# Retention, cross-attention and mixture-of-experts block over a resident activation tensor

A Trainium2 kernel in raw Bass, and a series of changes to it. Each change is traced through the code, then its result is given.

The activations of all 8 batches stay in `x_all`, and `retention`, `cross_attention` and `feed_forward` work on them in turn. In `cross_attention` the tensor engine walks batches, four head groups and 13 key chunks, writing scores to PSUM banks 0 to 3, weighted values to bank `PV`, and planned side work (`STREAM` items) to three rotating work banks. The scalar engine takes the exponentials, evacuates `PV` once per group and drains the items of `BY_ACT`; VectorE drains the maxima, normalisations and output projections. GpSimd splits the next batch's queries and keys, held in the four slots of `rest`, into two parts, and the sync engine spills and reloads them through DRAM. Counting semaphores such as `filled`, `drained_a`, `drained_v`, `split_done`, `exp_done`, `pv_used` and `pv_evac` order the engines.

## The inputs

The reference program's inputs, by name, type and shape:

~~~text
x: float32 [8, 512, 256]
ctx_1024: float32 [8, 1601, 256]
L0_attn_past_kv: float32 [16, 16, 16]
L0_attn_W_qkv: float32 [256, 768]
L0_attn_gn_weight: float32 [16]
L0_attn_gn_bias: float32 [16]
L0_xattn_Wq: float32 [256, 256]
L0_xattn_bq: float32 [256]
L0_xattn_Wk: float32 [256, 256]
L0_xattn_bk: float32 [256]
L0_xattn_Wv: float32 [256, 256]
L0_xattn_bv: float32 [256]
L0_xattn_Wo: float32 [256, 256]
L0_xattn_bo: float32 [256]
L0_ffn_gate_w: float32 [8, 256]
L0_ffn_lb_bias: float32 [8]
L0_ffn_expert_gate_w: float32 [8, 128, 256]
L0_ffn_expert_up_w: float32 [8, 128, 256]
L0_ffn_expert_down_w: float32 [8, 256, 128]
L0_ffn_shared_gate_w: float32 [256, 256]
L0_ffn_shared_up_w: float32 [256, 256]
L0_ffn_shared_down_w: float32 [256, 256]
~~~

## The kernel

This version passes the check below. Parts that the changes do not touch are left out, as marked.

~~~python
from contextlib import ExitStack
import numpy as np
import concourse.bass as bass
from concourse import mybir
F32 = mybir.dt.float32
BF16 = mybir.dt.bfloat16
F32R = mybir.dt.float32r
ALU = mybir.AluOpType
ACT = mybir.ActivationFunctionType
AX = mybir.AxisListType
P = 128
B, T, D, H = 8, 512, 256, 16
HD = D // H
TT = T // P
KT = D // P
HT = P // HD
NT = B * TT
S = 1601
SC = -(-S // P)
EPS = 1e-5
def widths(total, step):
    return [min(step, total - i) for i in range(0, total, step)]
R_BANKS = 6
SPLIT_PASSES = ((1, 0), (0, 1), (0, 0))
Y_BANKS = (7, 6)
R_ITEMS = 36
R_LINKS = 19
def retention(nc, x_all, ln2, io, cross_inputs):
    with ExitStack() as ctx:
        def sb(name, shape, dt=F32):
            return ctx.enter_context(nc.sbuf_tensor(name, shape, dt))
        def sem(name):
            return ctx.enter_context(nc.semaphore(name))
        ps = ctx.enter_context(nc.psum_tensor("r_ps", [P, 8, 512], F32))
# ... lines 35 to 85 left out
        NCONST = 10
        block = ctx.enter_context(nc.Block())
        @block.sync
        def _(sp):
            sp.dma_start(x_all[:, 0:TT, :], io["x"][0].rearrange("(n p) d -> p n d", p=P)).then_inc(x_loaded, 16)
            sp.dma_start(ident[:], io["ident"]).then_inc(ident_loaded, 16)
            sp.dma_start(wqkv[:], io["wqkv"].rearrange("(k p) n -> p k n", p=P)).then_inc(rw_loaded, 16)
            for t, name in ((kscale, "kscale"), (qdecay, "qdecay"), (headmask, "headmask"),
                            (blockmask, "blockmask"), (chunkdecay, "chunkdecay"), (meanw, "meanw"),
                            (decay, "decay"), (past, "past"), (gw, "gw"), (gb, "gb")):
                sp.dma_start(t[:], io[name]).then_inc(consts, 16)
            for b in range(1, B):
                sp.wait_ge(x_loaded, 16 * b)
                sp.dma_start(x_all[:, b * TT:(b + 1) * TT, :],
                             io["x"][b].rearrange("(n p) d -> p n d", p=P)).then_inc(x_loaded, 16)
            cross_inputs.load(sp, io)
        @block.tensor
        def _(pe):
# ... lines 104 to 131 left out
            def batch(b, last=False):
# ... lines 133 to 135 left out
                def bank():
# ... lines 137 to 139 left out
                    return (KT + k[0] - 1) % R_BANKS
                pe.wait_ge(drained, start if first else start - 1)
                for part in range(2):
                    if part and not first:
                        stats(b - 1)
                    for f in range(KT):
                        product(ps[:, bank(), :],
                                lambda l, kk: w_parts[l][:, kk, part * D + f * P:part * D + (f + 1) * P],
                                lambda r, kk: xnT[r][:, kk, :]).then_inc(filled, 1)
                for c in range(TT):
                    o = bank()
# ... lines 151 to 218 left out
        def _(act):
            def root(n):
                act.wait_ge(var_ready, n)
                nc.scalar.activation(std[:], var[:], ACT.Sqrt).then_inc(std_ready, 1)
            def widen(b, f):
                act.wait_ge(drained, KT + b * R_ITEMS + (f + 1))
                for h in range(HT):
                    ins = nc.scalar.activation(qwide[:, f, h, :], qT[:, f, :], ACT.Copy, scale=headmask[:, h:h + 1])
                    ins.then_inc(q_wide, 1)
            act.wait_ge(rw_loaded, 16)
            nc.scalar.activation(w_parts[0][:], wqkv[:], ACT.Copy).then_inc(rw_rounded, 1)
            root(1)
            act.wait_ge(consts, 16 * NCONST)
            widen(0, 0)
            widen(0, 1)
            root(2)
            with act.Fori(1, B - 1) as b:
                widen(b, 0)
                root(3 * b)
                widen(b, 1)
                root(3 * b + 1)
                root(3 * b + 2)
            widen(B - 1, 0)
            root(3 * B - 3)
            widen(B - 1, 1)
            root(3 * B - 2)
            root(3 * B - 1)
            root(3 * B)
        @block.gpsimd
        def _(pool):
            nc.gpsimd.memset(vz[:], 0.0).then_inc(vz_zero, 1)
            pool.wait_ge(rw_rounded, 1)
            nc.gpsimd.tensor_tensor(w_parts[1][:], wqkv[:], w_parts[0][:], ALU.subtract).then_inc(rw_split, 1)
            pool.wait_ge(consts, 16 * NCONST)
            def decay_q(b):
                pool.wait_ge(drained, KT + b * R_ITEMS + KT)
                qd = qdecay[:].unsqueeze(2).broadcast_to([P, KT, TT, P])
                nc.gpsimd.tensor_tensor(qg[:].rearrange("p k (c t) -> p k c t", c=TT),
                                        qT[:].rearrange("p k (c t) -> p k c t", c=TT), qd,
                                        ALU.mult).then_inc(q_decayed, 1)
            def group_norm(b):
                pool.wait_ge(affine_ready, b + 1)
                nc.gpsimd.tensor_tensor(pool_carrier[:], ga[:], gbm[:], ALU.add)
                for f in range(KT):
                    nc.gpsimd.tensor_scalar(y[:, f, :], rT[:, f, :], ga[:, f:f + 1], gbm[:, f:f + 1],
                                            ALU.mult, ALU.add).then_inc(y_ready, 1)
            decay_q(0)
            with pool.Fori(1, B) as b:
                decay_q(b)
                group_norm(b - 1)
            group_norm(B - 1)
# ... lines 270 to 291 left out
            def normalise(b, n):
                dve.wait_ge(std_ready, n)
                link(nc.vector.reciprocal(rstd[:], std[:]))
                for t in range(TT):
                    ins = nc.vector.tensor_scalar(xn[:, t, :], x_all[:, bass.ds(b * TT + t, 1), :].rearrange("p o d -> p (o d)"),
                                                  lmv[:, t, 0:1], rstd[:, t:t + 1], ALU.subtract, ALU.mult)
                ins.then_inc(xn_ready, 1)
# ... lines 299 to 431 left out
G = 4
GH = H // G
KPARTS = [1, 0, 0]
QPARTS = [0, 1, 0]
NB = len(KPARTS)
XR = NB * HD
MR = 2
ROWS = 64
PAIRS = GH // 2
FULL = S // 512
TAIL_AT = FULL * 512 - 1
TAIL = S - TAIL_AT
W_BANKS = 3
PIECE = 256
K_COLS = [(i * PIECE, w) for i, w in enumerate(widths(S, PIECE))]
Q_COLS = [(i * PIECE, w) for i, w in enumerate(widths(T, PIECE))]
NQ, NK = len(Q_COLS), len(K_COLS)
SPLITS = KT * NQ + KT * NK
WHOLE = 4
AHEAD = 4
NORM_CHUNK, SHIFT_CHUNK = 2, SC - 3
NEGM_AT = 320
BY_ACT = ("xnT", "q", "k", "v", "shift", "oT")
def maxima_items(g):
    out = []
    for pair in range(PAIRS):
        out += [("max", g, pair, half, t, i) for t in range(TT) for i in range(FULL) for half in range(2)]
        out += [("tails", g, pair, half) for half in range(2)]
    return out
def q_pieces():
    return [("q", f, i) for f in range(KT) for i in range(NQ)]
def k_pieces(f):
    return [("k", f, i) for i in range(NK)]
def v_pieces():
    return [("v", c) for c in range(SC)]
def pieces_of(prev, following):
    at = [[[] for _ in range(SC)] for _ in range(G)]
    def spread(g, chunks, items):
        for c, item in zip(chunks, items):
            at[g][c].append(item)
    others = [c for c in range(SC) if c not in (NORM_CHUNK, SHIFT_CHUNK)]
    if prev:
        spread(0, (NORM_CHUNK, 4, 5, 7, 8), [("norm", G - 1), ("oT", 0), ("oT", 1), ("wo", 0), ("wo", 1)])
    for g in range(1, G):
        at[g][NORM_CHUNK].append(("norm", g - 1))
    for g in range(G):
        if g < G - 1 or following:
            at[g][SHIFT_CHUNK].append(("shift", (g + 1) % G))
    if following:
        q, k, v = q_pieces(), [k_pieces(f) for f in range(KT)], v_pieces()
        spread(0, (6, 9, 11, 12), [v[0], ("xnT", 0), ("xnT", 1), q[0]])
        spread(1, others, q[1:4] + k[0] + v[1:2])
        spread(2, others, k[1] + v[2:6])
        spread(3, others, v[6:13])
    return at
def work_of(prev, following):
    first = [[[] for _ in range(SC)] for _ in range(G)]
    second = [[[] for _ in range(SC)] for _ in range(G)]
    early = 2 * 2 * AHEAD
    for g in range(G):
        if g < G - 1 or following:
            todo = maxima_items((g + 1) % G)
            if prev or g:
                todo = todo[early:]
            for c in range(SC - AHEAD):
                n = 2 * -(-len(todo) // (2 * (SC - AHEAD - c)))
                first[g][c] += todo[0:2]
                second[g][c] += todo[2:n]
                todo = todo[n:]
            assert not todo
        if g < G - 2 or following:
            todo = maxima_items((g + 2) % G)[:early]
            for c in range(SC - AHEAD, SC):
                first[g][c] += todo[0:2]
                second[g][c] += todo[2:4]
                todo = todo[4:]
    pieces = pieces_of(prev, following)
    return [[(first[g][c], second[g][c], pieces[g][c]) for c in range(SC)] for g in range(G)]
def order(plan):
    return [item for group in plan for chunk in group for part in chunk for item in part]
def prologue_items():
    out = [("xnT", f) for f in range(KT)] + q_pieces() + k_pieces(0) + v_pieces()
    todo, late = maxima_items(0), k_pieces(1)
    while todo:
# ... lines 516 to 520 left out
PLANS = [work_of(b > 0, b < B - 1) for b in range(B)]
PROLOGUE = prologue_items()
END = [("norm", G - 1), ("oT", 0), ("oT", 1), ("wo", 0), ("wo", 1)]
ITEMS = [PROLOGUE] + [order(plan) for plan in PLANS] + [END]
STREAM = [item for items in ITEMS for item in items]
STARTS = [sum(len(items) for items in ITEMS[:n]) for n in range(len(ITEMS))]
S_ITEMS = 2 * SC * G
LEADER, TRAILER = -1, B
# ... lines 529 to 532 left out
NTH = [nth_drain(n) for n in range(len(STREAM))]
def done(b, item):
    return NTH[index_of(b, item)]
class CrossInputs:
    def __init__(self, nc, ctx):
        def sb(name, shape):
            return ctx.enter_context(nc.sbuf_tensor(name, shape, F32))
        def sem(name):
            return ctx.enter_context(nc.semaphore(name))
# ... lines 542 to 555 left out
def cross_attention(nc, x_all, ln2, io, given):
    with ExitStack() as ctx:
        def sb(name, shape, dt=F32):
            return ctx.enter_context(nc.sbuf_tensor(name, shape, dt))
        def sem(name):
            return ctx.enter_context(nc.semaphore(name))
        ps = ctx.enter_context(nc.psum_tensor("x_ps", [P, 8, 512], F32))
        PV, WORK = 4, 5
# ... lines 564 to 586 left out
        k_dram = nc.dram_tensor("k_parts", [B, KT, 2, P, S], F32, kind="Internal").ap()
        q_dram = nc.dram_tensor("q_parts", [B, KT, 2, P, T], F32, kind="Internal").ap()
        pv_zeroed, identr_ready, ones_loaded = sem("pv_zeroed"), sem("identr_ready"), sem("ones_loaded")
        ones_set, zero_set, vst_set = sem("ones_set"), sem("zero_set"), sem("vst_set")
        filled, drained_v, drained_a = sem("w_filled"), sem("w_drained_v"), sem("w_drained_a")
        s_filled, exp_done, pv_used = sem("s_filled"), sem("exp_done"), sem("pv_used")
# ... lines 593 to 599 left out
        NCONST = 9
        MLOADS = 16 * GH
        KQ = 16 * 2 * NB * 2
        def split(engine, ops, dst, n, count, w):
            engine.wait_ge(drained_a, count)
            whole = rest[:, n % WHOLE, 0:w]
            ops.tensor_tensor(dst(0), whole, zero[:].broadcast_to([P, w]), ALU.add).then_inc(split_step, 1)
            engine.wait_ge(split_step, n + 1)
            ops.tensor_tensor(dst(1), whole, dst(0), ALU.subtract).then_inc(split_done, 1)
            engine.wait_ge(split_done, n + 1)
        def split_q(engine, ops, b, f, i, count):
            if b:
                engine.wait_ge(q_spilled, b * 16)
            c, w = Q_COLS[i]
            split(engine, ops, lambda j: qp[:, f, j, c:c + w], b * SPLITS + f * NQ + i, count, w)
        def split_k(engine, ops, b, f, i, count):
            c, w = K_COLS[i]
            if f:
                engine.wait_ge(k_spilled[0], b * 16 + 16)
            elif b:
                engine.wait_ge(k_spilled[1], b * 16)
            else:
                engine.wait_ge(ones_loaded, 16 * 2 * G)
            split(engine, ops, lambda j: kp[:, j, c:c + w], b * SPLITS + KT * NQ + f * NK + i, count, w)
        block = ctx.enter_context(nc.Block())
        @block.sync
        def _(sp):
            def spill_q(b):
                sp.wait_ge(split_done, b * SPLITS + KT * NQ)
                sp.dma_start(q_dram[b].rearrange("k j p t -> p (k j) t"),
                             qp[:].bitcast(F32).rearrange("p k j t -> p (k j) t")).then_inc(q_spilled, 16)
            def spill_k(b, f):
                sp.wait_ge(split_done, b * SPLITS + KT * NQ + (f + 1) * NK)
                sp.dma_start(k_dram[b, f].rearrange("j p t -> p j t"), kp[:].bitcast(F32)).then_inc(k_spilled[f], 16)
            def load_group(b, g):
                f, lo = g // 2, (g % 2) * GH * HD
                if lo == 0:
                    sp.wait_ge(k_spilled[f], b * 16 + 16)
                    if f == 0:
                        sp.wait_ge(q_spilled, b * 16 + 16)
                for dst, src, parts in ((qst[g], q_dram, QPARTS), (kst[g], k_dram, KPARTS)):
                    for half in range(2):
                        for n, part in enumerate(parts):
                            at = half * ROWS + n * HD
                            rows = src[b, f, part, lo:lo + GH * HD, :].rearrange("(j h d) c -> h d j c", h=2, d=HD)
                            sp.dma_start(dst[at:at + HD, :, :].bitcast(F32), rows[half]).then_inc(kq_loaded[g], 16)
            def attended(b, g):
                sp.wait_ge(s_filled, b * S_ITEMS + (g + 1) * 2 * SC)
            def load_shift(g, count):
                sp.wait_ge(drained_a, count)
                for j in range(GH):
                    at = (j % 2) * ROWS + XR
                    sp.dma_start(qst[g][at:at + MR, j // 2, :].bitcast(F32),
                                 mrows[j * MR:(j + 1) * MR, :].bitcast(F32)).then_inc(m_loaded, 16)
            sp.wait_ge(ones_set, 1)
            for g in range(G):
                for half in range(2):
                    at = half * ROWS + XR
                    sp.dma_start(kst[g][at:at + MR, :, :].bitcast(F32), ones[:].bitcast(F32)).then_inc(ones_loaded, 16)
            spill_q(0)
            for f in range(KT):
                spill_k(0, f)
                load_group(0, 2 * f)
                load_group(0, 2 * f + 1)
            load_shift(0, done(LEADER, ("shift", 0)))
            for b in range(B):
                following = b < B - 1
                if following:
                    sp.wait_ge(drained_a, done(b - 1, ("v", SC - 1)))
                    if b == 0:
# ... lines 670 to 674 left out
                for g in range(G):
                    if following and g > 1:
                        attended(b, g - 1)
                        load_group(b + 1, g - 1)
                    if g < G - 1 or following:
                        load_shift((g + 1) % G, done(b, ("shift", (g + 1) % G)))
                    if following and g == 1:
                        spill_q(b + 1)
                        spill_k(b + 1, 0)
                        load_group(b + 1, 0)
                    if following and g == 2:
                        spill_k(b + 1, 1)
        @block.tensor
        def _(pe):
# ... lines 689 to 693 left out
            def fill(b, n, g=0):
                item = STREAM[n]
                kind = item[0]
                if n >= W_BANKS:
                    pe.wait_ge(drained_a if STREAM[n - W_BANKS][0] in BY_ACT else drained_v, NTH[n - W_BANKS])
                o = ps[:, WORK + n % W_BANKS, :]
                if kind == "xnT":
# ... lines 701 to 703 left out
                elif kind == "q":
                    _, f, i = item
                    pe.wait_ge(drained_a, done(b, ("xnT", 1)))
                    c, w = Q_COLS[i]
                    for kk in range(KT):
# ... lines 709 to 724 left out
                elif kind == "max":
                    _, mg, pair, half, t, i = item
                    if (pair, half, t, i) == (0, 0, 0, 0):
                        pe.wait_ge(kq_loaded[mg], KQ * (1 if b < 0 else b + 1 + (mg <= g)))
                    rows = slice(half * ROWS, half * ROWS + XR)
                    m = pe.matmul(o, qst[mg][rows, pair, t * P:(t + 1) * P], kst[mg][rows, pair, i * 512:(i + 1) * 512],
# ... lines 731 to 740 left out
                elif kind == "shift":
                    pe.wait_ge(drained_v, done(b, ("tails", item[1], PAIRS - 1, 1)))
                    pe.wait_ge(identr_ready, 1)
                    for t in range(TT):
# ... lines 745 to 750 left out
                elif kind == "oT":
                    pe.wait_ge(drained_v, done(b, ("norm", G - 1)))
                    for t in range(TT):
                        m = pe.transpose(o[:, t * P:(t + 1) * P], o_all[:, t, item[1] * P:(item[1] + 1) * P],
                                         ident[:])
                elif kind == "wo":
                    pe.wait_ge(drained_a, done(b, ("oT", 1)))
                    for half in range(2):
                        t = 2 * item[1] + half
# ... lines 760 to 762 left out
                m.then_inc(filled, 1)
            def values(b, g, q):
                if q == 0:
                    if b or g:
                        pe.wait_ge(pv_evac, b * G + g)
                    else:
                        pe.wait_ge(pv_zeroed, 1)
                    pe.wait_ge(v_ready, b * 2 * G + 2 * (g + 1))
                pe.wait_ge(exp_done, b * S_ITEMS + (g * 2 * SC + 2 * (q + 1)))
                w = min(P, S - q * P)
                for j in range(GH):
                    slot = (g * 2 * SC + 2 * q + j // 2) % 4
                    m = pe.matmul(ps[32 * j:32 * j + HD + 1, PV, :], vst[g][0:w, q, j, :],
                                  probs[0:w, slot, j % 2, :], start=q == 0, stop=q == SC - 1)
                m.then_inc(pv_used, 1)
            def scores(b, g, c, pair):
# ... lines 779 to 782 left out
                for h in (1, 0):
                    rows = slice(h * ROWS, h * ROWS + XR + MR)
                    m = pe.matmul(ps[0:w, 2 * (n % 2) + h, :], kst[g][rows, pair, c * P:c * P + w],
                                  qst[g][rows, pair, :], start=True, stop=True)
                m.then_inc(s_filled, 1)
            for n in range(len(PROLOGUE)):
                fill(LEADER, n)
            pe.wait_ge(ones_loaded, 16 * 2 * G)
            n = len(PROLOGUE)
            for b in range(B):
                for g in range(G):
                    pe.wait_ge(m_loaded, MLOADS * (b * G + g + 1))
                    for c in range(SC):
                        *woven, pieces = PLANS[b][g][c]
                        for pair in range(2):
                            some = woven[pair]
                            ahead = len(some) - 1 if some and all(item[0] == "max" for item in some) else 0
                            for i in range(ahead):
                                fill(b, n + i, g)
                            scores(b, g, c, pair)
                            for i in range(ahead, len(some)):
                                fill(b, n + i, g)
                            n += len(some)
                        for i in range(len(pieces)):
                            fill(b, n + i, g)
                        n += len(pieces)
                        if c:
                            values(b, g, c - 1)
                        elif b or g:
                            values(b - (g == 0), (g - 1) % G, SC - 1)
            values(B - 1, G - 1, SC - 1)
            pe.wait_ge(pv_evac, B * G)
            for n in range(STARTS[-1], len(STREAM)):
                fill(TRAILER, n)
        @block.scalar
        def _(act):
            def drain(b, n, g=0):
                item = STREAM[n]
                kind = item[0]
                o = ps[:, WORK + n % W_BANKS, :]
                if kind == "q":
                    _, f, i = item
                    keep_whole(o, bq[:, f:f + 1], (b + 1) * SPLITS + f * NQ + i, Q_COLS[i][1], n)
                elif kind == "k":
                    _, f, i = item
                    keep_whole(o, bk[:, f:f + 1], (b + 1) * SPLITS + KT * NQ + f * NK + i, K_COLS[i][1], n)
                elif kind == "v":
                    c = item[1]
                    w = min(P, S - c * P)
                    if c == 0 and b >= 0:
                        act.wait_ge(v_ready, (b + 1) * 2 * G)
                    act.wait_ge(filled, n + 1)
                    nc.scalar.activation(v_all[0:w, c, :], o[0:w, 0:D], ACT.Copy).then_inc(drained_a, 1)
                elif kind == "xnT":
                    if b > 0:
                        act.wait_ge(drained_v, done(b, ("wo", 1)))
                    act.wait_ge(filled, n + 1)
                    nc.scalar.activation(xnT[:, item[1], :], o, ACT.Copy).then_inc(drained_a, 1)
                elif kind == "oT":
                    act.wait_ge(filled, n + 1)
                    nc.scalar.activation(oT[:, item[1], :], o, ACT.Copy).then_inc(drained_a, 1)
                elif kind == "shift":
                    if b >= 0:
                        act.wait_ge(m_loaded, (b * G + g + 1) * MLOADS)
                    act.wait_ge(filled, n + 1)
                    nc.scalar.activation(mrows[:], o[0:GH * MR, :], ACT.Copy).then_inc(drained_a, 1)
            def keep_whole(o, bias, i, w, n):
                if i >= WHOLE:
# ... lines 851 to 853 left out
            def evacuate(group):
                act.wait_ge(pv_used, group * SC)
                nc.scalar.activation(ou[:], ps[:, PV, :], ACT.Copy).then_inc(pv_evac, 1)
            act.wait_ge(consts, 16 * NCONST)
            for n in range(len(PROLOGUE)):
                if STREAM[n][0] in BY_ACT:
                    drain(LEADER, n)
            n = len(PROLOGUE)
            for b in range(B):
                for g in range(G):
                    for c in range(SC):
                        w = min(P, S - c * P)
                        for pair in range(2):
                            s = b * S_ITEMS + g * 2 * SC + 2 * c + pair
                            act.wait_ge(s_filled, s + 1)
                            if s >= 4:
                                act.wait_ge(pv_used, s // 2 - 1)
                            nc.scalar.activation(probs[0:w, s % 4, :, :], ps[0:w, 2 * (s % 2):2 * (s % 2) + 2, :],
                                                 ACT.Exp, scale=HD ** -0.5).then_inc(exp_done, 1)
                            if c == 1 and pair == 0 and (b or g):
                                if b and g == 0:
                                    act.wait_ge(drained_v, done(b - 1, ("norm", G - 2)))
                                elif b and g == 1:
                                    act.wait_ge(drained_v, done(b, ("norm", G - 1)))
                                elif g >= 2:
                                    act.wait_ge(drained_v, done(b, ("norm", g - 2)))
                                evacuate(b * G + g)
                        for item in [item for part in PLANS[b][g][c] for item in part]:
                            if item[0] in BY_ACT:
                                drain(b, n, g)
                            n += 1
            act.wait_ge(drained_v, done(B - 1, ("norm", G - 2)))
            evacuate(B * G)
            for n in range(STARTS[-1], len(STREAM)):
                if STREAM[n][0] in BY_ACT:
                    drain(TRAILER, n)
        @block.gpsimd
        def _(pool):
            nc.gpsimd.memset(zero[:], 0.0).then_inc(zero_set, 1)
            nc.gpsimd.memset(ones[:].bitcast(F32), 1.0).then_inc(ones_set, 1)
            for g in range(G):
                nc.gpsimd.memset(vst[g][:], 1.0).then_inc(vst_set, 1)
            def place_v(g):
                for rows, lo, hi in ((P, 0, SC - 1), (S - (SC - 1) * P, SC - 1, SC)):
                    cols = slice(g * GH * HD, (g + 1) * GH * HD)
                    nc.gpsimd.tensor_tensor(
                        vst[g][0:rows, lo:hi, :, 0:HD],
                        v_all[0:rows, lo:hi, cols].rearrange("p c (j d) -> p c j d", d=HD),
                        bv[0:rows, cols].rearrange("p (j d) -> p j d", d=HD).unsqueeze(1).broadcast_to(
                            [rows, hi - lo, GH, HD]), ALU.add).then_inc(v_ready, 1)
            def add_bias(b):
                pool.wait_ge(xn_ready, b + 1)
                xb = x_all[:, b * TT:(b + 1) * TT, :]
                nc.gpsimd.tensor_tensor(xb, xb, bo[:].unsqueeze(1).broadcast_to([P, TT, D]), ALU.add).then_inc(biased, 1)
            pool.wait_ge(zero_set, 1)
            pool.wait_ge(vst_set, G)
# ... lines 910 to 914 left out
            for b in range(B):
# ... lines 916 to 918 left out
                if b < B - 1:
                    for item in q_pieces() + k_pieces(0) + k_pieces(1):
                        if item[0] == "q":
                            split_q(pool, nc.gpsimd, b + 1, item[1], item[2], done(b, item))
                        else:
                            split_k(pool, nc.gpsimd, b + 1, item[1], item[2], done(b, item))
                    add_bias(b + 1)
                    pool.wait_ge(drained_a, done(b, ("v", SC - 1)))
# ... lines 927 to 930 left out
        def _(dve):
# ... lines 932 to 936 left out
            def normalise(b):
                for t in range(TT):
                    row = b * TT + t
                    ins = nc.vector.tensor_scalar(xn[:, t, :], x_all[:, row, :], ln2[:, row, 0:1], ln2[:, row, 1:2],
                                                  ALU.subtract, ALU.mult)
                ins.then_inc(xn_ready, 1)
            def drain(b, n, g=0):
                item = STREAM[n]
                kind = item[0]
                o = ps[:, WORK + n % W_BANKS, :]
                dve.wait_ge(filled, n + 1)
                if kind == "max":
                    _, _, pair, half, t, i = item
                    nc.vector.tensor_reduce(out=mx[:, 2 * pair + half, t, i:i + 1], in_=o, axis=AX.X,
                                            op=ALU.max).then_inc(drained_v, 1)
                elif kind == "tails":
                    _, _, pair, half = item
                    ins = nc.vector.tensor_reduce(out=mx[:, 2 * pair + half, :, FULL],
                                                  in_=o[:, 0:TT * TAIL].rearrange("p (t c) -> p t c", t=TT),
                                                  axis=AX.X, op=ALU.max)
                    if (pair, half) == (PAIRS - 1, 1):
                        shift_of(ins, o, b, g)
                    else:
                        ins.then_inc(drained_v, 1)
                elif kind == "norm":
                    lo = item[1] * GH * HD
                    if item[1] == 0 and b < B - 1:
                        dve.wait_ge(drained_a, done(b, ("xnT", 1)))
                    o4 = o.rearrange("p (t j e) -> p t j e", t=TT, j=GH)
                    link(nc.vector.reciprocal(rden[:], o4[:, :, :, HD]))
                    nc.vector.tensor_tensor(
                        o_all[:, :, lo:lo + GH * HD].rearrange("p t (j d) -> p t j d", d=HD),
                        o4[:, :, :, 0:HD], rden[:].unsqueeze(3).broadcast_to([P, TT, GH, HD]),
                        ALU.mult).then_inc(drained_v, 1)
                elif kind == "wo":
                    row = (b - 1) * TT + 2 * item[1]
                    dve.wait_ge(biased, b)
                    xb = x_all[:, row:row + 2, :]
                    nc.vector.tensor_tensor(xb, xb, o.rearrange("p (n d) -> p n d", n=2), ALU.add).then_inc(drained_v, 1)
            def shift_of(last, o, b, g):
# ... lines 977 to 980 left out
                if b >= 0:
                    dve.wait_ge(drained_a, done(b - 1, ("shift", 0)) if g == 0 else done(b, ("shift", g)))
                link(nc.vector.tensor_copy(mparts[:, :, :, 0], negm))
                nc.vector.tensor_tensor(mparts[:, :, :, 1], negm, mparts[:, :, :, 0],
                                        ALU.subtract).then_inc(drained_v, 1)
            dve.wait_ge(consts, 16 * NCONST)
            normalise(0)
            nc.vector.memset(ps[:, PV, :], 0.0).then_inc(pv_zeroed, 1)
            nc.vector.tensor_copy(identr[:], ident[:]).then_inc(identr_ready, 1)
            dve.wait_ge(zero_set, 1)
            for n, item in enumerate(PROLOGUE):
                if item[0] == "q":
                    split_q(dve, nc.vector, 0, item[1], item[2], NTH[n])
                elif item[0] == "k":
                    split_k(dve, nc.vector, 0, item[1], item[2], NTH[n])
                elif item[0] not in BY_ACT:
                    drain(LEADER, n)
            n = len(PROLOGUE)
            for b in range(B):
                for g in range(G):
                    for c in range(SC):
                        if g == 0 and c == 7 and b < B - 1:
                            dve.wait_ge(drained_a, done(b, ("oT", 1)) if b else done(LEADER, ("xnT", 1)))
                            normalise(b + 1)
                        for item in [item for part in PLANS[b][g][c] for item in part]:
                            if item[0] not in BY_ACT:
                                drain(b, n, g)
                            n += 1
            for n in range(STARTS[-1], len(STREAM)):
                if STREAM[n][0] not in BY_ACT:
                    drain(TRAILER, n)
E = 8
TOPK = 2
SH = 2
HID = E + SH
NG = NT // TT
UNCHOSEN = -1e30
LEAD = 2
SHARED = SH * NG
def feed_forward(nc, x_all, io, out):
    with ExitStack() as ctx:
        def sb(name, shape, dt=F32):
            return ctx.enter_context(nc.sbuf_tensor(name, shape, dt))
        def sem(name):
            return ctx.enter_context(nc.semaphore(name))
        def parts(name, shape):
            return [sb(name + part, shape, F32R) for part in ("_rounded", "_rest")]
        ps = ctx.enter_context(nc.psum_tensor("f_ps", [P, 8, 512], F32))
        GATE, UP, DOWN, MISC = 0, 2, 4, 6
        ident = sb("f_ident", [P, P])
        identb = sb("f_identb", [P, P], BF16)
        ones = sb("f_ones", [P, P])
        pickb = sb("f_pickb", [P, E * P], BF16)
        gate_w = sb("f_gate_w", [P, KT, E])
# ... lines 1035 to 1074 left out
        NCONST = 6
        ROOTS = (slice(0, TT), slice(TT, NT))
        S_SPLITS = 3
        def shared_parts(part):
            return (wg[part][:, :, E * P:], wu[part][:, :, E * P:], wd[part][:, E:, :])
        def routed(w):
            return w[:, :, 0:E * P]
        block = ctx.enter_context(nc.Block())
        @block.sync
        def _(sp):
            sp.dma_start(ident[:], io["ident"]).then_inc(consts, 16)
            sp.dma_start(gate_w[:], io["gate_w"].rearrange("(k p) n -> p k n", p=P)).then_inc(consts, 16)
            for t, name in ((lb, "lb"), (ones, "ones"), (identb, "identb"), (pickb, "pickb")):
                sp.dma_start(t[:], io[name]).then_inc(consts, 16)
            for n, name in enumerate(("wg", "wu")):
                sp.dma_start(raw_s[:, n], io[name][:, E * P:].rearrange("(k p) n -> p k n", p=P)).then_inc(ws_loaded, 16)
            sp.dma_start(raw_s[:, 2], io["wd"][E * P:].rearrange("(k p) n -> p k n", p=P)).then_inc(ws_loaded, 16)
            sp.dma_start(raw[:], io["wg"][:, 0:E * P].rearrange("(k p) n -> p k n", p=P)).then_inc(w_loaded, 16)
            sp.wait_ge(w_split, S_SPLITS + 1)
            sp.dma_start(raw[:], io["wu"][:, 0:E * P].rearrange("(k p) n -> p k n", p=P)).then_inc(w_loaded, 16)
            sp.wait_ge(w_split, S_SPLITS + 2)
            sp.dma_start(raw_d, io["wd"][0:E * P].rearrange("(k p) n -> p k n", p=P)).then_inc(w_loaded, 16)
            with sp.Fori(0, NG) as n:
                sp.wait_ge(down_drained, (NG + n) * 2 + 2)
                sp.dma_start(out[n].rearrange("(t p) d -> p t d", p=P), x_all[:, bass.ts(n, TT), :]).then_inc(stored, 16)
            sp.wait_ge(stored, 16 * NG)
        @block.tensor
        def _(pe):
# ... lines 1103 to 1123 left out
            def gate_up(n, j, number, buf, first=False):
# ... lines 1125 to 1136 left out
                product(ps[:, UP + buf, :], lambda part, kk: wu[part][:, kk, j * P:(j + 1) * P],
                        lambda part, kk: xnT[part][:, kk, cols]).then_inc(up_filled, 1)
            def down(j, number, buf, start, stop, group, first=False):
                pe.wait_ge(hid_split, number + 1)
# ... lines 1141 to 1178 left out
            def experts(n, first=False):
# ... lines 1180 to 1185 left out
                for e in range(E):
                    gate_up(n, e, at + e, e % 2)
                    if first and e == 0:
                        pe.wait_ge(sums_ready, 1)
                        pe.matmul(ps[:, MISC + 1, 0:2 * E], ones[:], sums[:], start=True, stop=True).then_inc(sums_filled, 1)
                    if e >= LEAD:
                        if first and e == LEAD:
# ... lines 1193 to 1202 left out
        def _(act):
# ... lines 1204 to 1213 left out
            def round_xnT(n):
                for f in range(KT):
                    act.wait_ge(xs_drained, n * KT + (f + 1))
                    nc.scalar.activation(xnT[0][:, f, bass.ts(n, T)], xs[:, f, :], ACT.Copy).then_inc(xnT_rounded, 1)
            for n, tiles in enumerate(ROOTS):
                act.wait_ge(var_ready, n + 1)
# ... lines 1220 to 1258 left out
        def _(pool):
            def rest_xnT(n):
                for f in range(KT):
                    pool.wait_ge(xnT_rounded, n * KT + (f + 1))
                    cols = bass.ts(n, T)
                    nc.gpsimd.tensor_tensor(xnT[1][:, f, cols], xs[:, f, :], xnT[0][:, f, cols],
                                            ALU.subtract).then_inc(xnT_split, 1)
            def rest_hid(number, buf):
                pool.wait_ge(hid_rounded, number + 1)
                nc.gpsimd.tensor_tensor(hid[1][:, buf, :], hid_whole[:, buf, :], hid[0][:, buf, :],
                                        ALU.subtract).then_inc(hid_split, 1)
            for n, (rounded, rest) in enumerate(zip(shared_parts(0), shared_parts(1))):
                pool.wait_ge(w_rounded, n + 1)
                nc.gpsimd.tensor_tensor(rest, raw_s[:, n], rounded, ALU.subtract).then_inc(w_split, 1)
            rest_xnT(0)
            for n, w in enumerate((wg, wu)):
                pool.wait_ge(w_rounded, S_SPLITS + n + 1)
                nc.gpsimd.tensor_tensor(routed(w[1]), raw[:], routed(w[0]), ALU.subtract).then_inc(w_split, 1)
                if n == 0:
                    rest_hid(0, 0)
                    rest_xnT(1)
                    rest_hid(1, 1)
            with pool.Fori(2, NG) as n:
                rest_xnT(n)
                for s in range(SH):
                    rest_hid(n * SH - SH + s, s)
            for s in range(SH):
                rest_hid(SHARED - SH + s, s)
            pool.wait_ge(w_rounded, S_SPLITS + 3)
            nc.gpsimd.tensor_tensor(wd[1][:, 0:E, :], raw_d, wd[0][:, 0:E, :], ALU.subtract).then_inc(w_split, 1)
            with pool.Fori(0, NG) as n:
                for e in range(E):
                    rest_hid(SHARED + n * E + e, e % 2)
# ... lines 1292 to 1298 left out
            def normalise(n):
                for t in range(TT):
                    row = bass.ds(n * TT + t, 1)
                    ins = nc.vector.tensor_scalar(
                        xn[:, t, :], x_all[:, row, :].rearrange("p o d -> p (o d)"),
                        mv[:, row, 0:1].rearrange("p o d -> p (o d)"), rstd[:, row], ALU.subtract, ALU.mult)
                ins.then_inc(xn_ready, 1)
# ... lines 1306 to 1414 left out
def build(nc, io, out, stage=3):
    with ExitStack() as ctx:
        x_all = ctx.enter_context(nc.sbuf_tensor("x_all", [P, NT, D], F32))
        ln2 = ctx.enter_context(nc.sbuf_tensor("ln2", [P, NT, 2], F32))
# ... lines 1419 to 1425 left out
        else:
            with nc.semaphore("dbg") as dbg, nc.Block() as block:
                @block.sync
                def _(sp):
                    sp.dma_start(out.rearrange("b (n p) d -> p (b n) d", p=P), x_all[:]).then_inc(dbg, 16)
                    sp.wait_ge(dbg, 16)
def shape_constants(bf16):
# ... lines 1433 to 1441 left out
    return {
# ... lines 1443 to 1450 left out
        "identb": np.eye(P, dtype=bf16),
        "pickb": (np.arange(P)[:, None] == np.arange(E * P)[None, :] // P).astype(bf16),
        "meanw": np.full((P, P), 1.0 / P, f),
    }
STAGE = 3
def kernel(**inputs):
    import ml_dtypes
    import concourse.bacc as bacc
    from concourse.bass_utils import run_bass_kernel_spmd as run
    a = {k: np.asarray(v) for k, v in inputs.items()}
    def rows(v):
        return np.broadcast_to(v[None, :], (P, v.shape[0]))
    arrays = dict(shape_constants(ml_dtypes.bfloat16))
    arrays.update({
        "x": a["x"],
        "wqkv": a["L0_attn_W_qkv"],
        "past": a["L0_attn_past_kv"].reshape(KT, P, HD).transpose(1, 0, 2),
        "gw": np.repeat(a["L0_attn_gn_weight"], HD).reshape(KT, P).T,
        "gb": np.repeat(a["L0_attn_gn_bias"], HD).reshape(KT, P).T,
        "ctxT": a["ctx_1024"].transpose(0, 2, 1),
        "wq": a["L0_xattn_Wq"].T,
        "wk": a["L0_xattn_Wk"].T,
        "wv": a["L0_xattn_Wv"].T,
        "wo": a["L0_xattn_Wo"].T,
        "bq": a["L0_xattn_bq"].reshape(KT, P).T,
        "bk": a["L0_xattn_bk"].reshape(KT, P).T,
        "bv": rows(a["L0_xattn_bv"]),
        "bo": rows(a["L0_xattn_bo"]),
        "gate_w": a["L0_ffn_gate_w"].T,
        "lb": rows(a["L0_ffn_lb_bias"]),
        "wg": np.concatenate([a["L0_ffn_expert_gate_w"].reshape(E * P, D), a["L0_ffn_shared_gate_w"]], 0).T,
        "wu": np.concatenate([a["L0_ffn_expert_up_w"].reshape(E * P, D), a["L0_ffn_shared_up_w"]], 0).T,
        "wd": np.concatenate([a["L0_ffn_expert_down_w"].transpose(0, 2, 1).reshape(E * P, D),
                              a["L0_ffn_shared_down_w"].T], 0),
    })
    nc = bacc.Bacc("TRN2", target_bir_lowering=False, num_devices=1)
    io = {}
    for name in arrays:
        arrays[name] = np.ascontiguousarray(arrays[name])
        io[name] = nc.dram_tensor("in_" + name, arrays[name].shape,
                                  mybir.dt.from_np(arrays[name].dtype), kind="ExternalInput").ap()
    out = nc.dram_tensor("out_0", (B, T, D), F32, kind="ExternalOutput").ap()
    build(nc, io, out, STAGE)
    r = run(nc, [{"in_" + n: v for n, v in arrays.items()}], core_ids=[0])
    return r.results[0]["out_0"]
~~~

## The check

Each version is built for the chip and then run in the instruction-level simulator with its race detector on. The run must end, and the outputs must be finite and agree with the reference within bounds. A version can fail by a data race (a PSUM bank conflict among them), a semaphore race, a deadlock, NaN or inf, wrong values, a read of memory that it has not written, or a refusal by the build. The simulator fills memory that was never written with NaN and refuses most reads of bytes that still belong to an earlier tile.

## Change 1, to the kernel above

~~~diff
--- before.py
+++ after.py
@@ -618,8 +618,6 @@
                 engine.wait_ge(k_spilled[0], b * 16 + 16)
             elif b:
                 engine.wait_ge(k_spilled[1], b * 16)
-            else:
-                engine.wait_ge(ones_loaded, 16 * 2 * G)
             split(engine, ops, lambda j: kp[:, j, c:c + w], b * SPLITS + KT * NQ + f * NK + i, count, w)
         block = ctx.enter_context(nc.Block())
         @block.sync
@@ -651,7 +649,6 @@
                     at = (j % 2) * ROWS + XR
                     sp.dma_start(qst[g][at:at + MR, j // 2, :].bitcast(F32),
                                  mrows[j * MR:(j + 1) * MR, :].bitcast(F32)).then_inc(m_loaded, 16)
-            sp.wait_ge(ones_set, 1)
             for g in range(G):
                 for half in range(2):
                     at = half * ROWS + XR
~~~

The change removes the wait on `ones_loaded` before batch 0's first `split_k` writes and the sync engine's wait on `ones_set` before its loads of `ones` into `kst`. Two things are to be checked: whether the DMAs that read `ones` are still ordered after the `memset` that fills it, and whether the first writes to `kp` cannot touch bytes that those DMAs still read.

`nc.gpsimd.memset(ones[:].bitcast(F32), 1.0).then_inc(ones_set, 1)` is the second instruction of this block's GpSimd stream, behind the `memset` of `zero`. The eight loads of `ones[:].bitcast(F32)` into `kst` now open the sync stream. The Trainium skill (Trainium Architecture — The Big Picture) says that each engine runs its own instruction stream and that engines synchronise only through semaphores. `ones_set` is still raised, but the loads no longer await it, so the first load can read `ones` before any write of this stage has reached those bytes.

The declaration of `ones` is left out, but its bytes must be those of `kp`: `ones` spans 2 × 1601 fp32 values per partition, as `kp` does, and the removed wait for 128 counts of `ones_loaded` held back the first `split_k` for exactly that reason. Without it `split` awaits only `drained_a` and its own steps, so it can also overwrite `ones` under a load. That second fault comes later, because VectorE first normalises and splits four `q` pieces. On a chip the rows of ones in `kst` could hold leftovers.

Verdict: it reads memory that it has not written, or goes out of bounds.

Result: the version read memory that it had not written, or went out of bounds.

~~~text
RuntimeError: Attempt to read data for sbuf tensor x_kp (id: 74) accessed memory that's potentially conflicting with
  - r_vz (line 31, 
~~~

## Change 2, to the kernel above

~~~diff
--- before.py
+++ after.py
@@ -449,7 +449,7 @@
 SPLITS = KT * NQ + KT * NK
 WHOLE = 4
 AHEAD = 4
-NORM_CHUNK, SHIFT_CHUNK = 2, SC - 3
+SHIFT_CHUNK = SC - 3
 NEGM_AT = 320
 BY_ACT = ("xnT", "q", "k", "v", "shift", "oT")
 def maxima_items(g):
@@ -469,20 +469,19 @@
     def spread(g, chunks, items):
         for c, item in zip(chunks, items):
             at[g][c].append(item)
-    others = [c for c in range(SC) if c not in (NORM_CHUNK, SHIFT_CHUNK)]
     if prev:
-        spread(0, (NORM_CHUNK, 4, 5, 7, 8), [("norm", G - 1), ("oT", 0), ("oT", 1), ("wo", 0), ("wo", 1)])
+        spread(0, (1, 3, 4, 6, 7), [("norm", G - 1), ("oT", 0), ("oT", 1), ("wo", 0), ("wo", 1)])
     for g in range(1, G):
-        at[g][NORM_CHUNK].append(("norm", g - 1))
+        at[g][1].append(("norm", g - 1))
     for g in range(G):
         if g < G - 1 or following:
             at[g][SHIFT_CHUNK].append(("shift", (g + 1) % G))
     if following:
         q, k, v = q_pieces(), [k_pieces(f) for f in range(KT)], v_pieces()
-        spread(0, (6, 9, 11, 12), [v[0], ("xnT", 0), ("xnT", 1), q[0]])
-        spread(1, others, q[1:4] + k[0] + v[1:2])
-        spread(2, others, k[1] + v[2:6])
-        spread(3, others, v[6:13])
+        spread(0, (5, 8, 9, 11, 12), [k[0][0], ("xnT", 0), ("xnT", 1), q[0], q[1]])
+        spread(1, (0, 2, 3, 4, 5, 6, 7, 8, 9, 11, 12), q[2:4] + k[0][1:] + v[0:3])
+        spread(2, (0, 2, 3, 4, 5, 6, 7, 8, 9, 11, 12), v[3:4] + k[1] + v[4:7])
+        spread(3, (0, 2, 3, 4, 5, 6), v[7:13])
     return at
 def work_of(prev, following):
     first = [[[] for _ in range(SC)] for _ in range(G)]
@@ -808,9 +807,7 @@
                         n += len(pieces)
                         if c:
                             values(b, g, c - 1)
-                        elif b or g:
-                            values(b - (g == 0), (g - 1) % G, SC - 1)
-            values(B - 1, G - 1, SC - 1)
+                    values(b, g, SC - 1)
             pe.wait_ge(pv_evac, B * G)
             for n in range(STARTS[-1], len(STREAM)):
                 fill(TRAILER, n)
@@ -870,7 +867,7 @@
                                 act.wait_ge(pv_used, s // 2 - 1)
                             nc.scalar.activation(probs[0:w, s % 4, :, :], ps[0:w, 2 * (s % 2):2 * (s % 2) + 2, :],
                                                  ACT.Exp, scale=HD ** -0.5).then_inc(exp_done, 1)
-                            if c == 1 and pair == 0 and (b or g):
+                            if c == 0 and pair == 0 and (b or g):
                                 if b and g == 0:
                                     act.wait_ge(drained_v, done(b - 1, ("norm", G - 2)))
                                 elif b and g == 1:
@@ -999,7 +996,7 @@
             for b in range(B):
                 for g in range(G):
                     for c in range(SC):
-                        if g == 0 and c == 7 and b < B - 1:
+                        if g == 0 and c == 6 and b < B - 1:
                             dve.wait_ge(drained_a, done(b, ("oT", 1)) if b else done(LEADER, ("xnT", 1)))
                             normalise(b + 1)
                         for item in [item for part in PLANS[b][g][c] for item in part]:
~~~

The change re-spreads the plan's pieces, puts the first `k` piece in group 0, issues each group's last `values` at its end, and moves `evacuate` and `normalise` one chunk earlier. Two things are to be checked: whether `evacuate`'s `pv_used` count is reached without later scalar work, and whether the `rest` slot `keep_whole` needs for `("k", 0, 0)` is freed without waiting on later items.

`evacuate(group)` awaits `group * SC` counts of `pv_used`, 13 per group, and each `values` call adds one. The group's last call now follows chunk 12 and awaits the group's 26 exponentials. The scalar engine issues all of these before the next group's chunk 0, where `evacuate` stands, so that count needs no later scalar work.

`SPLITS` is 4 + 14 = 18, so batch 1's `q` pieces carry numbers 18 to 21 and its `("k", 0, 0)` carries 22. Number 22 takes `rest` slot 22 % 4 = 2 under `if i >= WHOLE:`. Number 18, `("q", 0, 0)`, owns that slot first and gives it up when its split raises `split_done` to 19.

Batch 0's plan drains `("k", 0, 0)` in chunk 5 of group 0 and `("q", 0, 0)` in chunk 11. The scalar engine therefore stops in chunk 5 with `split_done` at 18. GpSimd's list begins with `q_pieces()`, and split 18 awaits the `drained_a` count of `("q", 0, 0)`. Only the scalar engine raises it, in chunk 11, behind the drain where it stands. The circle is closed.

Verdict: it deadlocks.

Result: the version deadlocked.

~~~text
DeadlockException: Deadlock detected!
simulate(): machine quiescent with 54 timeline(s) still parked — deadlock:
  core 0 I-12595: parked on SemWait { wait: SyncWait { sync_type: semaphore, id: 140, ant_name: Some("split_done"), wait_mode: sem_ge_imm, wait_value: Some(19), wait_reg: None }, receive_overhead_ns: 4 }
  core 0 I-15905: parked on SemWait { wait: SyncWait { sync_type: semaphore, id: 132, ant_name: Some("w_drained_a"), wait_mode: sem_ge_imm, wait_value: Some(39), wait_reg: None }, receive_overhead_ns: 35 }
  core 0 I-15907: parked on DeviceAcquire { device: Engine { engine: Pool, component: WAIT_STAGE }, role: OTHER, parts: DeviceParts { mask: 65535, mode: 0 } }
  core 0 I-15910: parked on DeviceAcquire { device: Engine { engine: Pool, component: WAIT_STAGE }, role: OTHER, parts: DeviceParts { mask: 65535, mode: 0 } }
[cut]
~~~

## Change 3, to the kernel above

~~~diff
--- before.py
+++ after.py
@@ -449,7 +449,7 @@
 SPLITS = KT * NQ + KT * NK
 WHOLE = 4
 AHEAD = 4
-NORM_CHUNK, SHIFT_CHUNK = 2, SC - 3
+SHIFT_CHUNK = SC - 3
 NEGM_AT = 320
 BY_ACT = ("xnT", "q", "k", "v", "shift", "oT")
 def maxima_items(g):
@@ -469,20 +469,19 @@
     def spread(g, chunks, items):
         for c, item in zip(chunks, items):
             at[g][c].append(item)
-    others = [c for c in range(SC) if c not in (NORM_CHUNK, SHIFT_CHUNK)]
     if prev:
-        spread(0, (NORM_CHUNK, 4, 5, 7, 8), [("norm", G - 1), ("oT", 0), ("oT", 1), ("wo", 0), ("wo", 1)])
+        spread(0, (1, 3, 4, 6, 7), [("norm", G - 1), ("oT", 0), ("oT", 1), ("wo", 0), ("wo", 1)])
     for g in range(1, G):
-        at[g][NORM_CHUNK].append(("norm", g - 1))
+        at[g][1].append(("norm", g - 1))
     for g in range(G):
         if g < G - 1 or following:
             at[g][SHIFT_CHUNK].append(("shift", (g + 1) % G))
     if following:
         q, k, v = q_pieces(), [k_pieces(f) for f in range(KT)], v_pieces()
-        spread(0, (6, 9, 11, 12), [v[0], ("xnT", 0), ("xnT", 1), q[0]])
-        spread(1, others, q[1:4] + k[0] + v[1:2])
-        spread(2, others, k[1] + v[2:6])
-        spread(3, others, v[6:13])
+        spread(0, (5, 8, 9, 11, 12), [v[0], ("xnT", 0), ("xnT", 1), q[0], q[1]])
+        spread(1, (0, 2, 3, 4, 5, 6, 7, 8, 9, 11, 12), q[2:4] + k[0] + v[1:3])
+        spread(2, (0, 2, 3, 4, 5, 6, 7, 8, 9, 11, 12), v[3:4] + k[1] + v[4:7])
+        spread(3, (0, 2, 3, 4, 5, 6), v[7:13])
     return at
 def work_of(prev, following):
     first = [[[] for _ in range(SC)] for _ in range(G)]
@@ -870,7 +869,7 @@
                                 act.wait_ge(pv_used, s // 2 - 1)
                             nc.scalar.activation(probs[0:w, s % 4, :, :], ps[0:w, 2 * (s % 2):2 * (s % 2) + 2, :],
                                                  ACT.Exp, scale=HD ** -0.5).then_inc(exp_done, 1)
-                            if c == 1 and pair == 0 and (b or g):
+                            if c == 0 and pair == 0 and (b or g):
                                 if b and g == 0:
                                     act.wait_ge(drained_v, done(b - 1, ("norm", G - 2)))
                                 elif b and g == 1:
@@ -999,7 +998,7 @@
             for b in range(B):
                 for g in range(G):
                     for c in range(SC):
-                        if g == 0 and c == 7 and b < B - 1:
+                        if g == 0 and c == 6 and b < B - 1:
                             dve.wait_ge(drained_a, done(b, ("oT", 1)) if b else done(LEADER, ("xnT", 1)))
                             normalise(b + 1)
                         for item in [item for part in PLANS[b][g][c] for item in part]:
~~~

The change re-spreads the plan's pieces over the chunks, with `norm` in chunk 1, and moves `evacuate` to chunk 0 and `normalise` to chunk 6. Two things are to be checked: whether the tensor engine reaches the `pv_used` count that `evacuate` awaits without scalar work queued behind it, and whether the `q` and `k` pieces still reach `rest` in the order `split` frees its slots.

`evacuate` awaits 13 × (4b + g) counts of `pv_used`. The last comes from `values(b - (g == 0), (g - 1) % G, SC - 1)`, issued after chunk 0's scores and pieces, while the scalar engine has taken only pair 0's exponential there. That call awaits exponentials of the previous group, all earlier. Pair 1's scores use banks 2 and 3, last read by chunk 12's pair 1. A `fill` awaits the item three back; chunk 0's only scalar-drained piece (`q[2]`, `v[3]` or `v[7]`) is its last item, so no `fill` there awaits a scalar drain of chunk 0. The count is reached.

The tuples and lists match in length: 5, 11, 11 and 6. `q[0]`, `q[1]` fall in chunks 11 and 12 of group 0, `q[2]`, `q[3]` in chunks 0 and 2 of group 1, `k[0]` in its chunks 3 to 9, and `k[1]` in chunks 2 to 8 of group 2. GpSimd splits in that same order, so the piece four numbers back in a `rest` slot is always drained and split first. Splits of `k[1]` await the spill of `k[0]`, which the sync engine issues behind waits for nothing later than group 1.

Verdict: it passes the check.

Result: the version passed the check.
